# A change to a kernel

A Trainium2 kernel in raw Bass. Each change is traced through the code before it is run; then its result is given, and at the end why.

## The inputs

The reference program's inputs, by name, type and shape:

~~~text
x: float32 [8, 512, 256]
ctx_1024: float32 [8, 512, 256]
L0_xattn_Wq: float32 [256, 256]
L0_xattn_bq: float32 [256]
L0_xattn_Wk: float32 [256, 256]
L0_xattn_bk: float32 [256]
L0_xattn_Wv: float32 [256, 256]
L0_xattn_bv: float32 [256]
L0_xattn_Wo: float32 [256, 256]
L0_xattn_bo: float32 [256]
L0_ffn_W1: float32 [8, 1024, 256]
L0_ffn_b1: float32 [8, 1024]
L0_ffn_W2: float32 [8, 256, 1024]
L0_ffn_b2: float32 [8, 256]
~~~

## The kernel

This version passes the check below. Parts that the changes do not touch are left out, as marked.

~~~python
from contextlib import ExitStack
import concourse.bass as bass
from concourse import mybir
F32 = mybir.dt.float32
F32R = mybir.dt.float32r
ALU = mybir.AluOpType
ACT = mybir.ActivationFunctionType
AX = mybir.AxisListType
P = 128
B = 8
S = 512
D = 256
H = 16
HD = D // H
INTER = 1024
C = S // P
F = D // P
OC = INTER // P
QUADS = H // 4
UNITS = QUADS * 16
# ... lines 21 to 23 left out
SCALE = float(HD) ** -0.5
SLOTS = ((0, 0), (1, 0), (0, 1), (1, 1))
ZROW, MROW = 64, 96
# ... lines 27 to 32 stand in the diff
FIRST_ORDER = ((1, 0), (0, 0), (1, 1), (0, 1))
FIRST_BANKS = (0, 4, 1, 5)
# ... lines 35 to 37 left out
LAST_WO_UNITS, LAST_WO_BANKS = (59, 60, 61, 63), (4, 5, 6, 1)
LAST_SUMS_BANK, LAST_INV_BANK = 2, 3
LAST_YT_BANKS = (4, 5)
LAST_Z_BANKS = (0, 3, 7, 2)
def xattn_ffn(nc, x, ctxT, wqT, bq, wkT, bk, wvT, bv, woT, bo, w1, b1, w2T, b2, out):
    with ExitStack() as stack:
        def sb(name, shape, dt=F32):
            return stack.enter_context(nc.sbuf_tensor(name, shape, dt))
        def pb(name):
            return stack.enter_context(nc.psum_tensor(name, [P, S], F32))
        def sem(name):
            return stack.enter_context(nc.semaphore(name))
        ident = sb("ident", [P, P])
        ones = sb("ones", [P, P])
        pick = sb("pick", [P, 4, 2])
# ... lines 53 to 73 stand in the diff
        rstd = [sb(f"rstd{i}", [P, C]) for i in range(2)]
        shift = [sb(f"shift{i}", [P, C]) for i in range(2)]
        hi = sb("hi", [P, 2, 2, S], F32R)
        lo = sb("lo", [P, 2, 2, S], F32R)
        qs = sb("qs", [P, H, S], F32R)
        ks = sb("ks", [P, H, S], F32R)
        v_nat = sb("v_nat", [P, C, D])
# ... lines 81 to 84 left out
        probs = [sb(f"probs{i}", [P, 4, S]) for i in range(2)]
        even_ctx = sb("even_ctx", [P, S])
        even_sum = sb("even_sum", [P, S])
        pair_ctx = sb("pair_ctx", [P, S])
        odd_sum = sb("odd_sum", [P, S])
# ... lines 90 to 108 stand in the diff
        misc = [pb("misc0"), pb("misc1")]
        misc += st_bank + nat_bank + [pv_bank]
        const_qk = sem("const_qk")
        const_in = sem("const_in")
        x_loaded = sem("x_loaded")
        ctx_loaded = sem("ctx_loaded")
        ffn_loaded = sem("ffn_loaded")
        stacked = [sem(f"stacked{g}") for g in range(QUADS)]
# ... lines 117 to 120 left out
        stored = sem("stored")
# ... lines 122 to 124 left out
        act_set = sem("act_set")
# ... lines 126 to 130 left out
        qk_done = sem("qk_done")
        v_done = sem("v_done")
        wo_done = sem("wo_done")
        b2_done = sem("b2_done")
        yT_done = sem("yT_done")
        z_done = sem("z_done")
        w21_done = sem("w21_done")
        exp_done = sem("exp_done")
# ... lines 139 to 144 stand in the diff
        b2_ready = sem("b2_ready")
        w21_first = sem("w21_first")
        w21_ready = sem("w21_ready")
# ... lines 148 to 154 left out
        y_ready = sem("y_ready")
        out_ready = sem("out_ready")
        stat_done = [sem("xstat_done"), sem("ystat_done")]
        aggr_done = [sem("xaggr_done"), sem("yaggr_done")]
        root_step = [sem("xroot_step"), sem("yroot_step")]
        rstd_ready = [sem("xrstd_ready"), sem("yrstd_ready")]
# ... lines 161 to 167 stand in the diff
        b2_part_ready = sem("b2_part_ready")
# ... lines 169 to 173 left out
        last_attn = sem("last_attn")
# ... lines 175 to 181 stand in the diff
        def nat_of(n):
            return nat_bank[n % NATS if n < UNITS - 1 else 1]
        def nats_of(b, u, post, prep):
            if not post and FIRST_LEAD + 2 * u < u + LEAD:
                return [(b, FIRST_LEAD + 2 * u + i) for i in range(2)]
            n = u + LEAD
            if n < UNITS:
# ... lines 189 to 195 stand in the diff
        def wait_apart(eng, s, value):
            wait(eng, s, value)
            if not isinstance(value, int):
                eng.sem_inc(passed[eng.engine], 1)
        def turns(eng, turn):
# ... lines 201 to 204 left out
            turn(B - 2, True, True, False)
            turn(B - 1, True, False, False)
        block = stack.enter_context(nc.Block())
        @block.sync
        def _(sp):
            def load_x(b):
# ... lines 211 to 216 stand in the diff
                sp.dma_start(b1_in[:, :], b1[b].rearrange("(p o) -> p o", o=OC)).then_inc(ffn_loaded, 16)
                sp.dma_start(b2_in[:, :], b2[b].rearrange("(a d) -> a d", a=1)).then_inc(ffn_loaded, 16)
            def stack_quad(b, g, blocks_done=(3, 4)):
                wait_apart(sp, lo_ready, 4 * b + blocks_done[g // 2])
                wait_apart(sp, st_done, UNITS * (b - 1) + 16 * g + 16)
                rows = slice(64 * (g % 2), 64 * (g % 2) + 64)
                for s, halves in enumerate(SLOTS):
                    for which, dst in ((0, qs), (1, ks)):
                        src = (hi, lo)[halves[which]]
                        sp.dma_start(dst[16 * s:16 * s + 16, 4 * g:4 * g + 4, :].bitcast(F32),
                                     src[rows, which, g // 2, :].bitcast(F32)).then_inc(stacked[g], 16)
            def store_max(b, g):
                wait_apart(sp, max_ready, 4 * b + g + 1)
                wait_apart(sp, st_done, UNITS * (b - 1) + 16 * g + 16)
                for r, src in enumerate((max_hi, max_lo)):
                    dst = qs[MROW + r:MROW + r + 1, 4 * g:4 * g + 4, :].bitcast(F32)
                    sp.dma_start(dst.rearrange("a h (c t) -> a (h c) t", c=C),
                                 src[:, :].bitcast(F32)).then_inc(max_rows, 16)
# ... lines 235 to 241 stand in the diff
                wait_apart(sp, odd_copied, n + 1)
# ... lines 243 to 245 left out
            def save_inverse(b, pair):
                n = 2 * b + pair
# ... lines 248 to 259 left out
            def turn(b, post, prep, load):
# ... lines 261 to 263 left out
                store_max(b, 1)
                if post:
# ... lines 266 to 269 left out
                    load_ffn(b)
# ... lines 271 to 276 stand in the diff
                store_max(b, 3)
                if post:
# ... lines 279 to 318 stand in the diff
            sp.wait_ge(stored, 32 * B)
        @block.tensor
        def _(pe):
            mm = nc.tensor.matmul
# ... lines 323 to 338 left out
            def pv(b, n):
                g, kc = n // 4, n % 4
                if kc == 0:
                    wait(pe, v_stacked, 4 * b + g + 1)
                    pair = 2 * b + g // 2
                    if g % 2:
                        wait(pe, even_out, pair + 1)
                    else:
                        wait(pe, odd_out, pair)
                wait(pe, exp_done, UNITS * b + 4 * n + 4)
                for j in range(4):
                    last = mm(pv_bank[32 * j:32 * j + 32, :], vs[:, kc, 4 * g + j, :],
# ... lines 351 to 356 stand in the diff
                                               normed[:, c, f * P:(f + 1) * P], ident[:, :])
                last.then_inc(done, 1)
            def xT(b, f, bank):
                wait(pe, norm_ready[0], 4 * b + 4)
                transposeT(bank, f, xT_done)
            def yT(b, f, bank):
                wait(pe, norm_ready[1], 4 * b + 4)
                transposeT(bank, f, yT_done)
            def maxT(b, g, bank):
                wait(pe, max_done, UNITS * b + 16 * g + 16)
                nc.tensor.transpose(misc[bank][0:16, 0:P], neg_max[:, g % 2, :],
# ... lines 368 to 404 stand in the diff
                f, o = n // OC, n % OC
                if n == 0:
                    wait(pe, ffn_loaded, 64 * (b + 1))
                last = mm(misc[bank][:, 0:D], w1_in[:, o, f * P:(f + 1) * P], w2_in[:, o, :],
                          start=(o == 0), stop=(o == OC - 1))
                if o == OC - 1:
                    last.then_inc(w21_done, 1)
            def jobs(b, u, post, prep):
# ... lines 413 to 480 left out
                if u in W21_UNITS[1]:
                    n = W21_UNITS[1].index(u)
                    if n == 0:
                        wait(pe, out_ready, 2 * b - 1 if post else 0)
                        wait(pe, max_ready, 4 * b + 4)
                    w21_part(b, OC + n, 0)
                if not prep and u in LAST_WO_UNITS:
                    c = LAST_WO_UNITS.index(u)
                    if c == 0:
# ... lines 490 to 497 stand in the diff
                    maxT(b + 1, 0, 1)
            def turn(b, post, prep, load):
                for u in range(UNITS):
                    st(b, u)
                    for row, n in nats_of(b, u, post, prep):
                        nat(row, n)
                    if u % 4 == 2:
                        if u > 4:
                            pv(b, u // 4 - 1)
# ... lines 507 to 514 stand in the diff
            pe.wait_ge(pool_set, 3)
# ... lines 516 to 526 stand in the diff
            for n in range(OC):
# ... lines 528 to 539 left out
            pe.wait_ge(exp_done, UNITS * B)
            for c in range(C):
                last = mm(misc[LAST_SUMS_BANK][:, 8 * c:8 * c + 8], odd_sum[:, c * P:(c + 1) * P],
                          pick[:, :, :].rearrange("p j t -> p (j t)"), start=True, stop=True)
            last.then_inc(last_sums, 1)
            pe.wait_ge(last_recip, 1)
            for c in range(C):
                last = mm(misc[LAST_INV_BANK][:, c * P:(c + 1) * P],
                          even_sum[:, c * P:(c + 1) * P], ident[:, :], start=True, stop=True)
# ... lines 549 to 556 stand in the diff
            for c in range(C):
                mm(misc[LAST_Z_BANKS[c]][:, 0:D], ones[:, :], b2_part[:, 0, :], start=True, stop=False)
            pe.wait_ge(norm_ready[1], 4 * LAST + 2)
            pe.wait_ge(last_norm, 2)
            for f in range(F):
                transposeT(LAST_YT_BANKS[f], f, yT_done)
# ... lines 563 to 571 stand in the diff
            def exp(b, u):
# ... lines 573 to 576 left out
                act.activation(probs[kc % 2][:, j, :], st_bank[u % 2][:, :], ACT.Exp).then_inc(exp_done, 1)
            def xT_copy(b, f, bank):
# ... lines 579 to 590 stand in the diff
                for g in (2 * m, 2 * m + 1):
                    wait(act, stacked[g], 128 * b)
                act.activation(hi[:, which, m, :], misc[bank][:, :], ACT.Identity,
                               bias=bqk[:, which, m:m + 1]).then_inc(hi_ready, 1)
            def even_quad(b, pair):
                n = 2 * b + pair
                wait(act, pv_done, 16 * b + 8 * pair + 4)
                wait(act, odd_out, n)
                wait(act, sums_in, 32 * n)
                act.activation(even_sum[:, :], pv_bank[:, :], ACT.Copy).then_inc(even_out, 1)
            def mask_even(b, pair):
                n = 2 * b + pair
                wait(act, even_out, n + 1)
                act.activation(even_ctx[:, :], even_sum[:, :], ACT.Copy,
                               scale=half_lo[:, 0:1]).then_inc(even_masked, 1)
# ... lines 606 to 610 left out
            def normalise(which, b, src, c0, c1):
                wait(act, rstd_ready[which], b + 1)
                for c in range(c0, c1):
                    act.activation(normed[:, c, :], src[:, c, :], ACT.Identity, bias=shift[which][:, c:c + 1],
                                   scale=rstd[which][:, c:c + 1]).then_inc(norm_ready[which], 1)
            def b2_copy(b):
                wait(act, b2_done, b + 1)
                wait(act, yb_ready, b)
                act.activation(b2_all[:, :], misc[0][:, 0:D], ACT.Copy).then_inc(b2_ready, 1)
            def w21_copy_first(b):
                wait(act, w21_done, 2 * b + 1)
                wait(act, w21_ready, b)
                act.activation(w21_half[:, :], misc[1][:, 0:D], ACT.Copy).then_inc(w21_first, 1)
# ... lines 624 to 632 stand in the diff
                    if post:
# ... lines 634 to 637 left out
                    if prep:
                        if u == 6:
                            wait(act, xT_done, 2 * (b + 1))
                            wait(act, yT_done, 2 * (b - 1) if post else 0)
# ... lines 642 to 653 left out
                    if not prep and u == 57:
                        wait(act, sums_in, 32 * (2 * b + 1))
                        act.activation(odd_sum[:, :], even_sum[:, :], ACT.Copy,
                                       scale=half_hi[:, 0:1]).then_inc(last_even, 1)
                    if post:
                        if u == 32:
                            b2_copy(b - 1)
                        if u == 33:
                            wait(act, xT_done, 2 * (b + 2) if prep else 0)
                            wait(act, yT_done, 2 * (b - 1))
                        if u in (33, 34):
                            normalise(1, b - 1, y, 2 * (u - 33), 2 * (u - 33) + 2)
                        if u == 37:
                            yT_copy(b - 1, 0, 0, prep)
                    if u == 35:
                        odd_quad(b, 0)
                    if post and u == 38:
# ... lines 671 to 694 stand in the diff
                g = n // 16
# ... lines 696 to 700 left out
            def max_halves(b, g, bank):
                wait(dve, maxT_done, 4 * b + g + 1)
                wait(dve, max_rows, 32 * (4 * b + g))
                dve.tensor_copy(max_hi[:, :], misc[bank][0:16, 0:P]).then_inc(maxhi_ready, 1)
# ... lines 705 to 707 left out
            def statistics(which, b, src, c0, c1):
                wait(dve, aggr_done[which], 4 * b)
                for c in range(c0, c1):
                    dve.bn_stats(stats[which][:, c, :], src[:, c, :]).then_inc(stat_done[which], 1)
            def aggregate(which, b):
                wait(dve, stat_done[which], 4 * b + 4)
                wait_apart(dve, norm_ready[which], 4 * b)
                for c in range(C):
                    dve.bn_aggr(mean_var[which][:, c, :], stats[which][:, c, :]).then_inc(aggr_done[which], 1)
            def lo_half(b, i, bank, order=QK_ORDER):
                which, m = order[i]
                wait(dve, hi_ready, 4 * b + i + 1)
# ... lines 720 to 730 stand in the diff
                wait(dve, odd_copied, n + 1)
                wait(dve, even_masked, n + 1)
                wait(dve, attn_ready, n)
                dve.scalar_tensor_tensor(pair_ctx[:, :], pv_bank[:, :], half_hi[:, 0:1], even_ctx[:, :],
                                         ALU.mult, ALU.add).then_inc(odd_out, 1)
            def invert(b, pair):
                n = 2 * b + pair
                wait_apart(dve, sums_in, 32 * n + 32)
                wait_apart(dve, inv_saved, 32 * n)
                dve.reciprocal(inv_small[:, :], sums[:, :]).then_inc(recip_ready, 1)
# ... lines 741 to 760 stand in the diff
                        row_max(row, n)
                    u0, row = (0, b + 1) if not post else (None, None)
                    if u >= 56 and load:
                        u0, row = 56, b + 2
                    if u0 is not None:
                        if u == u0:
                            wait(dve, x_loaded, 16 * (row + 1))
                        if u in (u0, u0 + 1):
                            c = 2 * (u - u0)
                            statistics(0, row, x_in, c, c + 2)
                        if u == u0 + 2:
                            aggregate(0, row)
                    if post:
                        if u == 3:
                            odd_quad(b - 1, 1)
                        if u == 11:
# ... lines 777 to 784 stand in the diff
                    if u == 24:
                        max_halves(b, 2, 0)
                    if post:
                        if u in (26, 29):
                            half = (u - 26) // 3
                            y_half(b - 1, half, 1 - half)
# ... lines 791 to 796 left out
                    if post and u in (46, 50):
                        half = (u - 46) // 4
# ... lines 799 to 806 left out
            halves = ident[:, :].rearrange("p (j h d) -> p h j d", j=4, h=2)
            dve.tensor_reduce(half_lo[:, :], halves[:, 0], AX.XY, ALU.add).then_inc(dve_set, 1)
            dve.tensor_reduce(half_hi[:, :], halves[:, 1], AX.XY, ALU.add).then_inc(dve_set, 1)
            dve.wait_ge(x_loaded, 16)
            statistics(0, 0, x_in, 0, 4)
            aggregate(0, 0)
# ... lines 813 to 823 stand in the diff
                row_max(0, n)
# ... lines 825 to 827 left out
            dve.wait_ge(pv_done, 16 * B)
            dve.wait_ge(last_even, 1)
            dve.scalar_tensor_tensor(odd_sum[:, :], pv_bank[:, :], half_lo[:, 0:1], odd_sum[:, :],
                                     ALU.mult, ALU.add).then_inc(last_comb, 1)
            dve.wait_ge(even_masked, 2 * B)
            dve.wait_ge(attn_ready, 2 * LAST + 1)
            dve.scalar_tensor_tensor(pair_ctx[:, :], pv_bank[:, :], half_hi[:, 0:1], even_ctx[:, :],
                                     ALU.mult, ALU.add).then_inc(odd_out, 1)
            dve.wait_ge(last_sums, 1)
            dve.wait_ge(inv_saved, 32 * (2 * LAST + 1))
            dve.reciprocal(inv_small[:, :], misc[LAST_SUMS_BANK][:, 0:32]).then_inc(recip_ready, 1)
            dve.wait_ge(recip_ready, 2 * B)
            dve.tensor_copy(even_sum[:, :].rearrange("p (k i) -> p k i", i=HD),
                            inv_small[:, :].unsqueeze(2).to_broadcast([P, 32, HD])).then_inc(last_recip, 1)
# ... lines 842 to 856 stand in the diff
            aggregate(1, LAST)
            dve.wait_ge(rstd_ready[1], B)
            dve.wait_ge(yT_done, 2 * LAST)
# ... lines 860 to 872 stand in the diff
        def _(pool):
            def inverse_root(which, b):
                wait(pool, aggr_done[which], 4 * b + 4)
                wait_apart(pool, norm_ready[which], 4 * b)
                pool.tensor_scalar(var_eps[which][:, :], mean_var[which][:, :, 1], EPS, None,
                                   ALU.add).then_inc(root_step[which], 1)
                wait(pool, root_step[which], 3 * b + 1)
                pool.tensor_tensor(rstd[which][:, :], var_eps[which][:, :], neg_half[:, :],
                                   ALU.pow).then_inc(root_step[which], 1)
# ... lines 882 to 885 left out
                pool.tensor_scalar(shift[which][:, :], shift[which][:, :], -1.0, None,
                                   ALU.mult).then_inc(rstd_ready[which], 1)
# ... lines 888 to 894 left out
            def divide(b, pair):
# ... lines 896 to 931 stand in the diff
                if prep:
                    inverse_root(0, b + 1)
                if post:
                    v_stack(b, 3)
                    divide(b - 1, 1)
# ... lines 937 to 952 stand in the diff
            pool.affine_select(out=ident[:, :], in_=ident[:, :], compare_op=ALU.not_equal, fill=1.0, base=0,
# ... lines 954 to 962 left out
            pool.wait_ge(rows_set, 3)
# ... lines 964 to 972 stand in the diff
    import numpy as np
# ... lines 974 to 1003 left out
~~~

## The check

Each version is built for the chip and then run in the instruction-level simulator with its race detector on. The run must end, and the outputs must be finite and agree with the reference within bounds. A version can fail by a data race, a semaphore race, a deadlock, NaN or inf, wrong values, a read of memory that it has not written, or a refusal by the build. The simulator fills memory that was never written with NaN and refuses most reads of bytes that still belong to an earlier tile.

## Change 1, to the kernel above

~~~diff
--- before.py
+++ after.py
@@ -27,6 +27,9 @@
 KN, KS = MROW, MROW + 2
 NATS = 3
 LAST = B - 1
+B2_STEPS = 11
+WQ, WK, WV, WO = range(4)
+ATTN_SPLIT = 56
 QK_ORDER = ((1, 0), (1, 1), (0, 0), (0, 1))
 QK_UNITS = (8, 9, 15, 16, 17, 19, 20, 21)
 QK_BANKS = (0, 1, 0, 1)
@@ -53,21 +56,19 @@
         half_lo = sb("half_lo", [P, 1])
         half_hi = sb("half_hi", [P, 1])
         neg_half = sb("neg_half", [P, C])
-        wq_in = sb("wq_in", [P, F, D])
-        wq = sb("wq", [P, F, D])
-        wk = sb("wk", [P, F, D])
-        wv = sb("wv", [P, F, D])
-        wo = sb("wo", [P, F, D])
+        w_hi = sb("w_hi", [P, 4, F, D], F32R)
+        w_lo = sb("w_lo", [P, 4, F, D], F32R)
         bq_in = sb("bq_in", [P, 2])
         bqk = sb("bqk", [P, 2, 2])
-        bv_all = sb("bv_all", [P, 2, D])
+        bv_all = sb("bv_all", [P, 1, D])
         bo_all = sb("bo_all", [P, D])
         x_in = sb("x_in", [P, C, D])
-        x_bo_next = sb("x_bo_next", [P, C, D])
-        x_bo = sb("x_bo", [P, C, D])
+        ctx_hi = sb("ctx_hi", [P, F, S], F32R)
+        ctx_lo = sb("ctx_lo", [P, F, S], F32R)
         ctx_in = sb("ctx_in", [P, F, S])
         normed = sb("normed", [P, C, D])
-        normedT = sb("normedT", [P, F, S])
+        normedT_hi = sb("normedT_hi", [P, F, S], F32R)
+        normedT_lo = sb("normedT_lo", [P, F, S], F32R)
         stats = [sb(f"stats{i}", [P, C, 6]) for i in range(2)]
         mean_var = [sb(f"mean_var{i}", [P, C, 2]) for i in range(2)]
         var_eps = [sb(f"var_eps{i}", [P, C]) for i in range(2)]
@@ -90,19 +91,20 @@
         sums = sb("sums", [P, 32])
         inv_small = sb("inv_small", [P, 32])
         inv_sum = sb("inv_sum", [P, S])
-        attnT = sb("attnT", [P, 2, S])
+        attnT_hi = sb("attnT_hi", [P, 2, S], F32R)
+        attnT_lo = sb("attnT_lo", [P, 2, S], F32R)
         y = sb("y", [P, C, D])
-        y_b = sb("y_b", [P, C, D])
-        res = sb("res", [P, C, D])
         w1_in = sb("w1_in", [P, OC, D])
         w2_in = sb("w2_in", [P, OC, D])
         b1_in = sb("b1_in", [P, OC])
         b2_in = sb("b2_in", [1, D])
-        b2_part = sb("b2_part", [P, OC, D])
+        b2_part = sb("b2_part", [P, 5, D])
         b2_all = sb("b2_all", [P, D])
         w21_half = sb("w21_half", [P, D])
-        w21 = sb("w21", [P, F, D])
+        w21_hi = sb("w21_hi", [P, F, D], F32R)
+        w21_lo = sb("w21_lo", [P, F, D], F32R)
         inv_dram = nc.dram_tensor("inv_dram", (4, 2, S), F32, kind="Internal").ap()
+        w_in = probs[0][:, :, :].rearrange("p w (f d) -> p w f d", f=F)
         st_bank = [pb("st0"), pb("st1")]
         nat_bank = [pb(f"nat{i}") for i in range(NATS)]
         pv_bank = pb("pv")
@@ -139,6 +141,13 @@
         xT_ready = sem("xT_ready")
         yT_ready = sem("yT_ready")
         hi_ready = sem("hi_ready")
+        xT_hi = sem("xT_hi")
+        yT_hi = sem("yT_hi")
+        ctx_hi_ready = sem("ctx_hi_ready")
+        attn_hi_ready = sem("attn_hi_ready")
+        w21_hi_ready = sem("w21_hi_ready")
+        w_hi_ready = sem("w_hi_ready")
+        w_ready = sem("w_ready")
         even_out = sem("even_out")
         even_masked = sem("even_masked")
         odd_copied = sem("odd_copied")
@@ -161,7 +170,9 @@
         norm_ready = [sem("xnorm_ready"), sem("ynorm_ready")]
         v_stacked = sem("v_stacked")
         attn_ready = sem("attn_ready")
-        xbo_next_ready = sem("xbo_next_ready")
+        ctx_ready = sem("ctx_ready")
+        divided = sem("divided")
+        y_loaded = sem("y_loaded")
         xbo_ready = sem("xbo_ready")
         yb_ready = sem("yb_ready")
         b2_step = sem("b2_step")
@@ -175,7 +186,6 @@
         last_wo = sem("last_wo")
         last_y = sem("last_y")
         last_norm = sem("last_norm")
-        last_yT = sem("last_yT")
         last_z = sem("last_z")
         passed = {e.engine: sem(f"passed_{n}") for e, n in
                   ((nc.sync, "sp"), (nc.vector, "dve"), (nc.gpsimd, "pool"))}
@@ -189,7 +199,7 @@
                 return [(b, n)]
             return [(b + 1, n - UNITS)] if prep else []
         CONSTS_QK = 4 * 16
-        CONSTS = 5 * 16
+        CONSTS = 4 * 16
         def wait(eng, s, value):
             if not (isinstance(value, int) and value <= 0):
                 eng.wait_ge(s, value)
@@ -211,6 +221,9 @@
                 sp.dma_start(x_in[:, :, :], x[b].rearrange("(p c) d -> p c d", c=C)).then_inc(x_loaded, 16)
             def load_ctx(b):
                 sp.dma_start(ctx_in[:, :, :], ctxT[b].rearrange("f p s -> p f s")).then_inc(ctx_loaded, 16)
+            def load_y(b):
+                wait_apart(sp, stored, 32 * b)
+                sp.dma_start(y[:, :, :], x[b].rearrange("(p c) d -> p c d", c=C)).then_inc(y_loaded, 16)
             def load_ffn(b):
                 sp.dma_start(w1_in[:, :, :], w1[b].rearrange("(p o) d -> p o d", o=OC)).then_inc(ffn_loaded, 16)
                 sp.dma_start(w2_in[:, :, :], w2T[b].rearrange("(p o) d -> p o d", o=OC)).then_inc(ffn_loaded, 16)
@@ -235,7 +248,7 @@
             def store_out(b, half):
                 wait_apart(sp, out_ready, 2 * b + half + 1)
                 sp.dma_start(out[b].rearrange("(p c) d -> p c d", c=C)[:, 2 * half:2 * half + 2, :],
-                             res[:, 2 * half:2 * half + 2, :]).then_inc(stored, 16)
+                             y[:, 2 * half:2 * half + 2, :]).then_inc(stored, 16)
             def gather_sums(b, pair):
                 n = 2 * b + pair
                 wait_apart(sp, even_out, n + 1)
@@ -271,6 +284,12 @@
                 if prep:
                     stack_quad(b + 1, 0)
                 store_max(b, 2)
+                if load:
+                    wait_apart(sp, norm_ready[0], 4 * (b + 2))
+                    load_x(b + 2)
+                    wait_apart(sp, v_done, 2 * (b + 2))
+                    wait_apart(sp, qk_done, 4 * (b + 2))
+                    load_ctx(b + 2)
                 if prep:
                     stack_quad(b + 1, 1)
                 gather_sums(b, 0)
@@ -279,40 +298,34 @@
                     store_out(b - 1, 0)
                     store_out(b - 1, 1)
                 save_inverse(b, 0)
-                if load:
-                    wait_apart(sp, norm_ready[0], 4 * (b + 2))
-                    wait_apart(sp, xbo_next_ready, b + 2)
-                    load_x(b + 2)
                 spread_inverse(b, 0)
-                if load:
-                    wait_apart(sp, v_done, 2 * (b + 2))
-                    wait_apart(sp, qk_done, 4 * (b + 2))
-                    load_ctx(b + 2)
+                load_y(b)
                 if prep:
                     stack_quad(b + 1, 2)
                     store_max(b + 1, 0)
+            def load_w(which, src, done):
+                sp.dma_start(w_in[:, which], src.rearrange("(f p) d -> p f d", p=P)).then_inc(done, 16)
             load_x(0)
-            sp.dma_start(wk[:, :, :], wkT.rearrange("(f p) d -> p f d", p=P)).then_inc(const_qk, 16)
+            load_ctx(0)
+            load_w(WK, wkT, const_qk)
             sp.dma_start(bqk[:, 1, :], bk).then_inc(const_qk, 16)
-            load_ctx(0)
-            sp.dma_start(wq_in[:, :, :], wqT.rearrange("(f p) d -> p f d", p=P)).then_inc(const_qk, 16)
+            load_w(WQ, wqT, const_qk)
             sp.dma_start(bq_in[:, :], bq).then_inc(const_qk, 16)
-            sp.dma_start(wv[:, :, :], wvT.rearrange("(f p) d -> p f d", p=P)).then_inc(const_in, 16)
-            for i in range(2):
-                sp.dma_start(bv_all[:, i, :], bv.partition_broadcast(P)).then_inc(const_in, 16)
+            load_w(WV, wvT, const_in)
+            sp.dma_start(bv_all[:, 0, :], bv.partition_broadcast(P)).then_inc(const_in, 16)
             sp.dma_start(bo_all[:, :], bo.partition_broadcast(P)).then_inc(const_in, 16)
-            sp.dma_start(wo[:, :, :], woT.rearrange("(f p) d -> p f d", p=P)).then_inc(const_in, 16)
+            load_w(WO, woT, const_in)
             load_ffn(0)
-            for g in range(QUADS - 1):
+            for g in range(QUADS):
+                if g == 2:
+                    sp.wait_ge(norm_ready[0], 4)
+                    load_x(1)
+                    sp.wait_ge(v_done, 2)
+                    sp.wait_ge(qk_done, 4)
+                    load_ctx(1)
+                if g == 3:
+                    store_max(0, 0)
                 stack_quad(0, g, (2, 4))
-            store_max(0, 0)
-            stack_quad(0, QUADS - 1)
-            sp.wait_ge(norm_ready[0], 4)
-            sp.wait_ge(xbo_next_ready, 1)
-            load_x(1)
-            sp.wait_ge(v_done, 2)
-            sp.wait_ge(qk_done, 4)
-            load_ctx(1)
             turns(sp, turn)
             store_out(LAST, 0)
             store_out(LAST, 1)
@@ -351,6 +364,13 @@
                               probs[n % 2][:, j, :], start=(kc == 0), stop=(kc == 3),
                               tile_position=(0, 32 * j), skip_group_check=True)
                 last.then_inc(pv_done, 1)
+            def product(dst, left, right, start=True, stop=True):
+                for n, (i, j) in enumerate(((0, 0), (1, 0), (0, 1))):
+                    last = mm(dst, left[i], right[j], start=start and n == 0, stop=stop and n == 2)
+                return last
+            def halves(pair, *index):
+                return [t[index] for t in pair]
+            ALL = slice(None)
             def transposeT(bank, f, done):
                 for c in range(C):
                     last = nc.tensor.transpose(misc[bank][:, c * P:(c + 1) * P],
@@ -368,37 +388,42 @@
                                     ident[:, :]).then_inc(maxT_done, 1)
             def qk(b, i, bank, f, order=QK_ORDER):
                 which, m = order[i]
-                src, w = (normedT, wq) if which == 0 else (ctx_in, wk)
-                last = mm(misc[bank][:, :], w[:, f, m * P:(m + 1) * P], src[:, f, :],
-                          start=(f == 0), stop=(f == F - 1))
+                src, w = ((normedT_hi, normedT_lo), WQ) if which == 0 else ((ctx_hi, ctx_lo), WK)
+                last = product(misc[bank][:, :], halves((w_hi, w_lo), ALL, w, f, slice(m * P, (m + 1) * P)),
+                               halves(src, ALL, f, ALL), start=(f == 0), stop=(f == F - 1))
                 if f == F - 1:
                     last.then_inc(qk_done, 1)
             def v(b, c, bank):
                 if c == 0:
-                    wait(pe, ctx_loaded, 16 * (b + 1))
+                    wait(pe, ctx_ready, b + 1)
                 for f in range(F):
-                    last = mm(misc[bank][:, (c % 2) * D:(c % 2 + 1) * D], ctx_in[:, f, c * P:(c + 1) * P],
-                              wv[:, f, :], start=(f == 0), stop=(f == F - 1))
+                    last = product(misc[bank][:, (c % 2) * D:(c % 2 + 1) * D],
+                                   halves((ctx_hi, ctx_lo), ALL, f, slice(c * P, (c + 1) * P)),
+                                   halves((w_hi, w_lo), ALL, WV, f, ALL), start=(f == 0), stop=(f == F - 1))
                 if c % 2:
                     last.then_inc(v_done, 1)
+            def wo_part(dst, c, f):
+                return product(dst, halves((attnT_hi, attnT_lo), ALL, f, slice(c * P, (c + 1) * P)),
+                               halves((w_hi, w_lo), ALL, WO, f, ALL), start=(f == 0), stop=(f == F - 1))
             def wo_(b, c, bank):
                 if c == 0:
                     wait(pe, attn_ready, 2 * b + 2)
                 for f in range(F):
-                    last = mm(misc[bank][:, (c % 2) * D:(c % 2 + 1) * D], attnT[:, f, c * P:(c + 1) * P],
-                              wo[:, f, :], start=(f == 0), stop=(f == F - 1))
+                    last = wo_part(misc[bank][:, (c % 2) * D:(c % 2 + 1) * D], c, f)
                 if c % 2:
                     last.then_inc(wo_done, 1)
             def b2sum(b, bank):
                 wait(pe, b2_part_ready, b + 1)
                 mm(misc[bank][:, 0:D], ones[:, :], b2_part[:, 0, :], start=True, stop=True).then_inc(b2_done, 1)
+            def z_part(dst, c, f, start):
+                return product(dst, halves((normedT_hi, normedT_lo), ALL, f, slice(c * P, (c + 1) * P)),
+                               halves((w21_hi, w21_lo), ALL, f, ALL), start=start, stop=(f == F - 1))
             def z(b, c, bank):
                 if c == 0:
                     wait(pe, yT_ready, 2 * b + 2)
                     wait(pe, w21_ready, b + 1)
                 for f in range(F):
-                    last = mm(misc[bank][:, (c % 2) * D:(c % 2 + 1) * D], normedT[:, f, c * P:(c + 1) * P],
-                              w21[:, f, :], start=(f == 0), stop=(f == F - 1))
+                    last = z_part(misc[bank][:, (c % 2) * D:(c % 2 + 1) * D], c, f, f == 0)
                 if c % 2:
                     last.then_inc(z_done, 1)
             def w21_part(b, n, bank):
@@ -490,8 +515,7 @@
                         wait(pe, attn_ready, 2 * b + 1)
                         wait(pe, max_done, UNITS * B)
                         wait(pe, out_ready, 2 * b)
-                    mm(misc[LAST_WO_BANKS[c]][:, 0:D], attnT[:, 0, c * P:(c + 1) * P], wo[:, 0, :],
-                       start=True, stop=False)
+                    wo_part(misc[LAST_WO_BANKS[c]][:, 0:D], c, 0)
                 if u == 54 and prep:
                     wait(pe, out_ready, 2 * b if post else 0)
                     wait(pe, w21_first, b + 1)
@@ -507,8 +531,8 @@
                         elif post:
                             pv(b - 1, 15)
                     jobs(b, u, post, prep)
-            pe.wait_ge(const_qk, CONSTS_QK)
-            pe.wait_ge(ctx_loaded, 16)
+            pe.wait_ge(ctx_ready, 1)
+            pe.wait_ge(w_ready, 1)
             for i in (0,):
                 for f in range(F):
                     qk(0, i, FIRST_BANKS[i], f, FIRST_ORDER)
@@ -516,11 +540,11 @@
             xT(0, 0, 2)
             xT(0, 1, 3)
             pe.wait_ge(xT_ready, 2)
-            pe.wait_ge(act_set, 1)
+            pe.wait_ge(w_ready, 2)
             for i in (1, 2, 3):
                 for f in range(F):
                     qk(0, i, FIRST_BANKS[i], f, FIRST_ORDER)
-            pe.wait_ge(const_in, CONSTS)
+            pe.wait_ge(w_ready, 4)
             for c in range(C):
                 v(0, c, 6 + c // 2)
             pe.wait_ge(lo_ready, 4)
@@ -549,8 +573,7 @@
             last.then_inc(last_inv, 1)
             pe.wait_ge(last_attn, 1)
             for c in range(C):
-                mm(misc[LAST_WO_BANKS[c]][:, 0:D], attnT[:, 1, c * P:(c + 1) * P], wo[:, 1, :],
-                   start=False, stop=True).then_inc(last_wo, 1)
+                wo_part(misc[LAST_WO_BANKS[c]][:, 0:D], c, 1).then_inc(last_wo, 1)
             pe.wait_ge(b2_part_ready, B)
             pe.wait_ge(w21_ready, B)
             pe.wait_ge(odd_out, 2 * B)
@@ -563,9 +586,8 @@
             for c in range(C):
                 for f in range(F):
                     if c == 0:
-                        pe.wait_ge((yT_ready, last_yT)[f], (2 * LAST + 1, 1)[f])
-                    last = mm(misc[LAST_Z_BANKS[c]][:, 0:D], normedT[:, f, c * P:(c + 1) * P], w21[:, f, :],
-                              start=False, stop=(f == F - 1))
+                        pe.wait_ge(yT_ready, 2 * LAST + f + 1)
+                    last = z_part(misc[LAST_Z_BANKS[c]][:, 0:D], c, f, False)
                 last.then_inc(last_z, 1)
         @block.scalar
         def _(act):
@@ -579,12 +601,12 @@
                 wait(act, xT_done, 2 * b + f + 1)
                 wait(act, z_done, 2 * (b - 2))
                 wait(act, qk_done, 4 * b)
-                act.activation(normedT[:, f, :], misc[bank][:, :], ACT.Copy).then_inc(xT_ready, 1)
+                act.activation(normedT_hi[:, f, :], misc[bank][:, :], ACT.Copy).then_inc(xT_hi, 1)
             def yT_copy(b, f, bank, prep):
                 wait(act, yT_done, 2 * b + f + 1)
                 wait(act, qk_done, 4 * (b + 2) if prep else 0)
                 wait(act, z_done, 2 * b)
-                act.activation(normedT[:, f, :], misc[bank][:, :], ACT.Copy).then_inc(yT_ready, 1)
+                act.activation(normedT_hi[:, f, :], misc[bank][:, :], ACT.Copy).then_inc(yT_hi, 1)
             def hi_half(b, i, bank, order=QK_ORDER):
                 which, m = order[i]
                 wait(act, qk_done, 4 * b + i + 1)
@@ -624,9 +646,19 @@
             def w21_copy(b):
                 wait(act, z_done, 2 * b)
                 wait(act, w21_first, b + 1)
-                act.activation(w21[:, 0, :], w21_half[:, :], ACT.Copy)
+                act.activation(w21_hi[:, 0, :], w21_half[:, :], ACT.Copy).then_inc(w21_hi_ready, 1)
                 wait(act, w21_done, 2 * b + 2)
-                act.activation(w21[:, 1, :], misc[0][:, 0:D], ACT.Copy).then_inc(w21_ready, 1)
+                act.activation(w21_hi[:, 1, :], misc[0][:, 0:D], ACT.Copy).then_inc(w21_hi_ready, 1)
+            def ctx_split(b):
+                wait(act, ctx_loaded, 16 * (b + 1))
+                wait(act, v_done, 2 * b)
+                wait(act, qk_done, 4 * b)
+                act.activation(ctx_hi[:, :, :], ctx_in[:, :, :], ACT.Copy).then_inc(ctx_hi_ready, 1)
+            def attn_split(b, pair):
+                n = 2 * b + pair
+                wait(act, divided, n + 1)
+                wait(act, wo_done, 2 * b)
+                act.activation(attnT_hi[:, pair, :], pair_ctx[:, :], ACT.Copy).then_inc(attn_hi_ready, 1)
             def turn(b, post, prep, load):
                 for u in range(UNITS):
                     exp(b, u)
@@ -671,24 +703,39 @@
                         w21_copy_first(b)
                     if post and u == 41:
                         yT_copy(b - 1, 1, 1, prep)
+                    if post and u == 21:
+                        attn_split(b - 1, 1)
+                    if load and u == 43:
+                        ctx_split(b + 2)
+                    if u == ATTN_SPLIT:
+                        attn_split(b, 0)
             act.wait_ge(const_qk, CONSTS_QK)
-            act.activation(wq[:, :, :], wq_in[:, :, :], ACT.Copy, scale=SCALE).then_inc(act_set, 1)
+            act.activation(w_hi[:, WK], w_in[:, WK], ACT.Copy).then_inc(w_hi_ready, 1)
+            ctx_split(0)
+            act.activation(w_hi[:, WQ], w_in[:, WQ], ACT.Copy, scale=SCALE).then_inc(w_hi_ready, 1)
             act.activation(bqk[:, 0, :], bq_in[:, :], ACT.Copy, scale=SCALE).then_inc(act_set, 1)
-            act.wait_ge(x_loaded, 16)
             normalise(0, 0, x_in, 0, C)
+            act.wait_ge(act_set, 1)
             hi_half(0, 0, FIRST_BANKS[0], FIRST_ORDER)
             xT_copy(0, 0, 2)
             xT_copy(0, 1, 3)
-            act.wait_ge(act_set, 2)
+            act.wait_ge(const_in, CONSTS)
+            for w in (WV, WO):
+                act.activation(w_hi[:, w], w_in[:, w], ACT.Copy).then_inc(w_hi_ready, 1)
             for i in (1, 2, 3):
                 hi_half(0, i, FIRST_BANKS[i], FIRST_ORDER)
             w21_copy_first(0)
             act.wait_ge(dve_set, 4)
+            act.wait_ge(w_ready, 4)
+            act.wait_ge(ctx_loaded, 32)
+            ctx_split(1)
             turns(act, turn)
             w21_copy(LAST)
+            attn_split(LAST, 1)
             act.wait_ge(yT_done, 2 * LAST)
             normalise(1, LAST, y, 0, 2)
-            yT_copy(LAST, 0, LAST_YT_BANKS[0], False)
+            for f in range(F):
+                yT_copy(LAST, f, LAST_YT_BANKS[f], False)
         @block.vector
         def _(dve):
             def row_max(b, n):
@@ -720,11 +767,32 @@
                 dve.scalar_tensor_tensor(lo[:, which, m, :], misc[bank][:, :], bqk[:, which, m:m + 1],
                                          hi[:, which, m, :].bitcast(F32), ALU.add,
                                          ALU.subtract).then_inc(lo_ready, 1)
+            def rest(dst, src, hi_part, done):
+                dve.tensor_tensor(dst, src, hi_part.bitcast(F32), ALU.subtract).then_inc(done, 1)
+            def xT_rest(b, f, bank):
+                wait(dve, xT_hi, 2 * b + f + 1)
+                wait(dve, qk_done, 4 * b)
+                wait(dve, z_done, 2 * (b - 2))
+                rest(normedT_lo[:, f, :], misc[bank][:, :], normedT_hi[:, f, :], xT_ready)
+            def yT_rest(b, f, bank, prep):
+                wait(dve, yT_hi, 2 * b + f + 1)
+                wait(dve, qk_done, 4 * (b + 2) if prep else 0)
+                wait(dve, z_done, 2 * b)
+                rest(normedT_lo[:, f, :], misc[bank][:, :], normedT_hi[:, f, :], yT_ready)
+            def w21_rest(b):
+                wait(dve, w21_hi_ready, 2 * b + 2)
+                wait(dve, z_done, 2 * b)
+                dve.tensor_tensor(w21_lo[:, 0, :], w21_half[:, :], w21_hi[:, 0, :].bitcast(F32), ALU.subtract)
+                rest(w21_lo[:, 1, :], misc[0][:, 0:D], w21_hi[:, 1, :], w21_ready)
+            def w_rest(w):
+                wait(dve, w_hi_ready, (WK, WQ, WV, WO).index(w) + 1)
+                dve.scalar_tensor_tensor(w_lo[:, w], w_in[:, w], SCALE if w == WQ else 1.0,
+                                         w_hi[:, w].bitcast(F32), ALU.mult, ALU.subtract).then_inc(w_ready, 1)
             def v_copy(b, half, bank):
                 wait(dve, v_done, 2 * b + half + 1)
                 wait(dve, v_stacked, 4 * b)
                 dve.tensor_tensor(v_nat[:, 2 * half:2 * half + 2, :],
-                                  misc[bank][:, :].rearrange("p (c d) -> p c d", c=2), bv_all[:, :, :],
+                                  misc[bank][:, :].rearrange("p (c d) -> p c d", c=2), bv_all[:, :, :].to_broadcast([P, 2, D]),
                                   ALU.add).then_inc(v_ready, 1)
             def odd_quad(b, pair):
                 n = 2 * b + pair
@@ -741,20 +809,17 @@
             def y_half(b, half, bank):
                 wait(dve, wo_done, 2 * b + half + 1)
                 wait(dve, xbo_ready, b + 1)
-                wait(dve, yb_ready, b)
-                wait(dve, norm_ready[1], 4 * b)
                 dve.tensor_tensor(y[:, 2 * half:2 * half + 2, :],
                                   misc[bank][:, :].rearrange("p (c d) -> p c d", c=2),
-                                  x_bo[:, 2 * half:2 * half + 2, :], ALU.add).then_inc(y_ready, 1)
+                                  y[:, 2 * half:2 * half + 2, :], ALU.add).then_inc(y_ready, 1)
                 wait(dve, y_ready, 2 * b + half + 1)
                 statistics(1, b, y, 2 * half, 2 * half + 2)
             def out_half(b, half, bank):
                 wait(dve, z_done, 2 * b + half + 1)
                 wait(dve, yb_ready, b + 1)
-                wait(dve, stored, 32 * b)
-                dve.tensor_tensor(res[:, 2 * half:2 * half + 2, :],
+                dve.tensor_tensor(y[:, 2 * half:2 * half + 2, :],
                                   misc[bank][:, :].rearrange("p (c d) -> p c d", c=2),
-                                  y_b[:, 2 * half:2 * half + 2, :], ALU.add).then_inc(out_ready, 1)
+                                  y[:, 2 * half:2 * half + 2, :], ALU.add).then_inc(out_ready, 1)
             def turn(b, post, prep, load):
                 for u in range(UNITS):
                     for row, n in nats_of(b, u, post, prep):
@@ -777,8 +842,15 @@
                             invert(b - 1, 1)
                     if prep and u in (4, 6):
                         v_copy(b + 1, (u - 4) // 2, (6 - u) // 2)
+                    if post and u == 2:
+                        w21_rest(b - 1)
                     if u == 8:
                         max_halves(b, 1, 1)
+                    if prep and u in (13, 14):
+                        xT_rest(b + 1, u - 13, 14 - u)
+                    if post and u in (38, 42):
+                        f = (u - 38) // 4
+                        yT_rest(b - 1, f, f, prep)
                     if prep and u in HALF_UNITS:
                         i = HALF_UNITS.index(u)
                         lo_half(b + 1, i, QK_BANKS[i])
@@ -813,11 +885,18 @@
             dve.tensor_copy(pick[:, :, 0], halves[:, 1, :, 0])
             dve.tensor_copy(pick[:, :, 1], halves[:, 0, :, 0]).then_inc(dve_set, 1)
             dve.memset(ks[ZROW:MROW, 8:H, :].bitcast(F32), 0.0).then_inc(dve_set, 1)
-            dve.wait_ge(act_set, 2)
-            dve.wait_ge(const_qk, CONSTS_QK)
-            for i in range(4):
+            w_rest(WK)
+            dve.wait_ge(ctx_hi_ready, 1)
+            rest(ctx_lo[:, :, :], ctx_in[:, :, :], ctx_hi[:, :, :], ctx_ready)
+            w_rest(WQ)
+            dve.wait_ge(act_set, 1)
+            lo_half(0, 0, FIRST_BANKS[0], FIRST_ORDER)
+            for f in range(F):
+                xT_rest(0, f, 2 + f)
+            w_rest(WV)
+            w_rest(WO)
+            for i in (1, 2, 3):
                 lo_half(0, i, FIRST_BANKS[i], FIRST_ORDER)
-            dve.wait_ge(const_in, CONSTS)
             v_copy(0, 0, 6)
             v_copy(0, 1, 7)
             for n in range(FIRST_LEAD):
@@ -842,15 +921,15 @@
             dve.wait_ge(last_inv, 1)
             dve.wait_ge(odd_out, 2 * B)
             dve.wait_ge(wo_done, 2 * LAST)
-            dve.tensor_tensor(attnT[:, 1, :], pair_ctx[:, :], misc[LAST_INV_BANK][:, :],
-                              ALU.mult).then_inc(last_attn, 1)
+            dve.tensor_tensor(pair_ctx[:, :], pair_ctx[:, :], misc[LAST_INV_BANK][:, :],
+                              ALU.mult).then_inc(divided, 1)
+            dve.wait_ge(attn_hi_ready, 2 * B)
+            rest(attnT_lo[:, 1, :], pair_ctx[:, :], attnT_hi[:, 1, :], last_attn)
             dve.wait_ge(xbo_ready, B)
-            dve.wait_ge(yb_ready, LAST)
-            dve.wait_ge(norm_ready[1], 4 * LAST)
             dve.wait_ge(aggr_done[1], 4 * LAST)
             for c in range(C):
                 dve.wait_ge(last_wo, c + 1)
-                dve.tensor_tensor(y[:, c, :], misc[LAST_WO_BANKS[c]][:, 0:D], x_bo[:, c, :],
+                dve.tensor_tensor(y[:, c, :], misc[LAST_WO_BANKS[c]][:, 0:D], y[:, c, :],
                                   ALU.add).then_inc(last_y, 1)
                 dve.wait_ge(last_y, c + 1)
                 dve.bn_stats(stats[1][:, c, :], y[:, c, :]).then_inc(stat_done[1], 1)
@@ -860,13 +939,11 @@
             for c in (2, 3):
                 dve.tensor_scalar(normed[:, c, :], y[:, c, :], rstd[1][:, c:c + 1], shift[1][:, c:c + 1],
                                   ALU.mult, ALU.add).then_inc(last_norm, 1)
-            dve.wait_ge(yT_done, 2 * B)
-            dve.wait_ge(z_done, 2 * LAST)
-            dve.tensor_copy(normedT[:, 1, :], misc[LAST_YT_BANKS[1]][:, :]).then_inc(last_yT, 1)
-            dve.wait_ge(stored, 32 * LAST)
+            for f in range(F):
+                yT_rest(LAST, f, LAST_YT_BANKS[f], False)
             for c in range(C):
                 dve.wait_ge(last_z, c + 1)
-                last = dve.tensor_tensor(res[:, c, :], misc[LAST_Z_BANKS[c]][:, 0:D], y[:, c, :], ALU.add)
+                last = dve.tensor_tensor(y[:, c, :], misc[LAST_Z_BANKS[c]][:, 0:D], y[:, c, :], ALU.add)
                 if c % 2:
                     last.then_inc(out_ready, 1)
         @block.gpsimd
@@ -896,36 +973,45 @@
                 n = 2 * b + pair
                 wait(pool, inv_ready, 16 * n + 16)
                 wait(pool, odd_out, n + 1)
-                wait(pool, wo_done, 2 * b)
-                pool.tensor_tensor(attnT[:, pair, :], pair_ctx[:, :], inv_sum[:, :],
-                                   ALU.mult).then_inc(attn_ready, 1)
-            def keep_next(b):
-                wait(pool, x_loaded, 16 * (b + 1))
-                wait(pool, xbo_ready, b)
+                pool.tensor_tensor(pair_ctx[:, :], pair_ctx[:, :], inv_sum[:, :], ALU.mult).then_inc(divided, 1)
+            def attn_rest(b, pair):
+                n = 2 * b + pair
+                wait(pool, attn_hi_ready, n + 1)
+                pool.tensor_tensor(attnT_lo[:, pair, :], pair_ctx[:, :], attnT_hi[:, pair, :].bitcast(F32),
+                                   ALU.subtract).then_inc(attn_ready, 1)
+            def ctx_rest(b):
+                wait(pool, ctx_hi_ready, b + 1)
+                pool.tensor_tensor(ctx_lo[:, :, :], ctx_in[:, :, :], ctx_hi[:, :, :].bitcast(F32),
+                                   ALU.subtract).then_inc(ctx_ready, 1)
+            def add_bo(b):
+                wait(pool, y_loaded, 16 * (b + 1))
                 for c in range(C):
-                    last = pool.tensor_tensor(x_bo_next[:, c, :], x_in[:, c, :], bo_all[:, :], ALU.add)
-                last.then_inc(xbo_next_ready, 1)
-            def keep(b):
-                wait(pool, xbo_next_ready, b + 1)
-                wait_apart(pool, y_ready, 2 * b)
-                pool.tensor_copy(x_bo[:, :, :], x_bo_next[:, :, :]).then_inc(xbo_ready, 1)
+                    last = pool.tensor_tensor(y[:, c, :], y[:, c, :], bo_all[:, :], ALU.add)
+                last.then_inc(xbo_ready, 1)
             def add_b2(b):
-                wait(pool, y_ready, 2 * b + 2)
+                wait(pool, norm_ready[1], 4 * b + 4)
                 wait(pool, b2_ready, b + 1)
-                wait(pool, out_ready, 2 * b)
                 for c in range(C):
-                    last = pool.tensor_tensor(y_b[:, c, :], y[:, c, :], b2_all[:, :], ALU.add)
+                    last = pool.tensor_tensor(y[:, c, :], y[:, c, :], b2_all[:, :], ALU.add)
                 last.then_inc(yb_ready, 1)
             def b2_parts(b):
                 wait(pool, ffn_loaded, 64 * (b + 1))
                 wait(pool, b2_done, b)
-                pool.tensor_tensor(b2_part[:, :, :], w2_in[:, :, :], b1_in[:, :].unsqueeze(2).to_broadcast([P, OC, D]),
+                pool.tensor_tensor(b2_part[:, 0:4, :], w2_in[:, 0:4, :],
+                                   b1_in[:, 0:4].unsqueeze(2).to_broadcast([P, 4, D]),
                                    ALU.mult).then_inc(b2_step, 1)
-                for k, width in enumerate((4, 2, 1)):
-                    wait(pool, b2_step, 4 * b + k + 1)
+                for k in range(4):
+                    wait(pool, b2_step, B2_STEPS * b + 2 * k + 1)
+                    pool.tensor_tensor(b2_part[:, 4, :], w2_in[:, 4 + k, :],
+                                       b1_in[:, 4 + k:5 + k].to_broadcast([P, D]), ALU.mult).then_inc(b2_step, 1)
+                    wait(pool, b2_step, B2_STEPS * b + 2 * k + 2)
+                    pool.tensor_tensor(b2_part[:, k, :], b2_part[:, k, :], b2_part[:, 4, :],
+                                       ALU.add).then_inc(b2_step, 1)
+                for k, width in enumerate((2, 1)):
+                    wait(pool, b2_step, B2_STEPS * b + k + 9)
                     pool.tensor_tensor(b2_part[:, 0:width, :], b2_part[:, 0:width, :],
                                        b2_part[:, width:2 * width, :], ALU.add).then_inc(b2_step, 1)
-                wait(pool, b2_step, 4 * b + 4)
+                wait(pool, b2_step, B2_STEPS * b + B2_STEPS)
                 pool.tensor_tensor(b2_part[0:1, 0, :], b2_part[0:1, 0, :], b2_in[:, :],
                                    ALU.add).then_inc(b2_part_ready, 1)
             def turn(b, post, prep, load):
@@ -937,16 +1023,19 @@
                 if prep:
                     v_stack(b + 1, 0)
                 if post:
+                    attn_rest(b - 1, 1)
                     inverse_root(1, b - 1)
                     add_b2(b - 1)
-                keep(b)
                 if prep:
                     v_stack(b + 1, 1)
-                    keep_next(b + 1)
+                if load:
+                    ctx_rest(b + 2)
                 divide(b, 0)
                 b2_parts(b)
+                attn_rest(b, 0)
                 if prep:
                     v_stack(b + 1, 2)
+                add_bo(b)
             pool.memset(ident[:, :], 0.0).then_inc(pool_set, 1)
             pool.memset(neg_half[:, :], -0.5).then_inc(pool_set, 1)
             pool.wait_ge(pool_set, 1)
@@ -964,9 +1053,9 @@
             pool.memset(ks[MROW:KS, :, :].bitcast(F32), 1.0).then_inc(rows_set, 1)
             pool.wait_ge(rows_set, 4)
             pool.wait_ge(const_in, CONSTS)
-            keep_next(0)
             for g in range(QUADS):
                 v_stack(0, g)
+            ctx_rest(1)
             turns(pool, turn)
             inverse_root(1, LAST)
 def kernel(**inputs):
~~~

### Trace

1. Hunks in diff order.
- Constants B2_STEPS, WQ..WO, ATTN_SPLIT.
- Buffers: weights, ctx, normedT, attnT and w21 become F32R hi/lo pairs; x_bo, x_bo_next, y_b and res go; b2_part has 5 rows; w_in is a view of probs[0].
- Semaphores: *_hi, ctx_ready, divided, y_loaded, w_ready and w21_hi_ready added; xbo_next_ready and last_yT dropped; CONSTS = 64.
- SP: load_y; store_out from y; x/ctx loads moved earlier; new prologue order.
- PE: product() of three matmuls in qk, v, wo, z.
- ACT: ctx_split, attn_split, w21_copy into w21_hi, tail.
- DVE: rest, xT_rest, yT_rest, w21_rest, w_rest, in-place y, prologue, tail.
- Pool: in-place divide, attn_rest, ctx_rest, add_bo, in-place add_b2, longer b2_parts.

2. Space, bytes per partition. Removed: 10240 (five weights) + 16384 (x_bo, x_bo_next, y_b, res) + 8192 (normedT, attnT) + 2048 (w21) + 8192 (b2_part) + 2048 (bv_all) = 47104. Added: 16384 (w) + 8192 (ctx) + 8192 (normedT) + 8192 (attnT) + 4096 (w21) + 5120 + 1024 = 51200. Growth is 4096. Printed buffers: small ones and biases about 3.8 KB, w 16384, x_in/ctx_in/normed 12288, ctx pair 8192, normedT pair 8192, hi/lo 16384, qs/ks 65536, v_nat 4096, probs 16384, four context buffers 8192, inv_sum 2048, attnT pair 8192, y 4096, w1/w2 16384, b2 buffers 7168, w21 set 5120: about 202450. Lines 81 to 84 hold vs and the max buffers, about 9.3 KB if vs is 32 wide. The sum is about 211.8 KB of decimal bytes against about 212,800 (the Trainium skill's SBUF page: about 208 KiB usable on trn2). Close, but it fits on that estimate; lines 81 to 84 are left out.

3. Does w_in survive until its readers finish? probs[0] is first written by exp in turn 0. ACT runs `act.wait_ge(w_ready, 4)` before `turns(act, turn)`, and w_ready counts the four DVE w_rest operations, each behind its w_hi_ready. Closed.

4. Prologue counts. const_qk: WK, bqk, WQ, bq_in = 64. const_in: WV, bv, bo, WO = 64. w_hi_ready order is WK, WQ, WV, WO, matching `(WK, WQ, WV, WO).index(w) + 1`. DVE reads bv_all after w_rest(WV), which follows ACT's const_in wait. PE needs ctx_ready 1 and w_ready 1, then xT_ready 2, w_ready 2, w_ready 4. DVE reaches each after ACT: WK, ctx, WQ, bqk, hi_half 0, xT 0/1. hi_half 0 needs qk_done 1, which PE gives after w_ready 1. No cycle there.

5. SP at g == 2 waits v_done 2 and qk_done 4 before `load_ctx(1)`. v(0) followed ctx_ready 1, so both readers of ctx_in are finished. ctx_split(1) also waits for v_done 2, so Pool's increment of ctx_ready to 2 comes after DVE's to 1: no mixed wait. In turn b, ctx_rest(b+2) likewise waits ctx_hi_ready b+3. Closed.

6. b2_parts: 1 + 4*2 + 2 = 11 increments per row. Waits inside: 1, 2, 3, ..., 8 in the k loop, then 9, 10, and 11 at the end. For b = 1 the base is 11. Rows 4..7 fold into rows 0..3, then 2, then 1. Correct sum. The wait that guards load_ffn's overwrite of w2_in is among left-out lines and is not guessed at.

7. y in place. load_y(b) waits stored 32*b; add_bo waits y_loaded 16*(b+1); y_half waits xbo_ready b+1; add_b2 waits norm_ready[1] at 4*b+4, after ACT read y; out_half waits yb_ready b+1; the stores wait out_ready. For row 0, 3 and 7 each stage has a wait on the previous one. Closed.

8. pair_ctx: divide gives divided n+1; ACT attn_split waits it and wo_done 2*b; Pool attn_rest waits attn_hi_ready n+1 and raises attn_ready; the next odd_quad waits attn_ready n. At the end, DVE raises divided to 16, ACT attn_split(LAST, 1) raises attn_hi_ready to 16, DVE waits 2*B = 16. Count agrees.

9. product(): (0,0), (1,0), (0,1), start only on the first, stop only on the last, gated by f. wo_part with f = 0 opens the group and f = 1 closes it. z_part with start False continues the F32 b2 matmul in the bank. Arithmetic holds.

10. w21. Before the change, `act.activation(w21[:, 1, :], ...).then_inc(w21_ready, 1)` raised w21_ready for every row, LAST included, because the ACT tail calls `w21_copy(LAST)`. Now both copies raise w21_hi_ready, and w21_ready is raised only by `rest(w21_lo[:, 1, :], misc[0][:, 0:D], w21_hi[:, 1, :], w21_ready)` inside w21_rest. Who calls w21_rest, and for which rows?

11. The only call is `if post and u == 2: w21_rest(b - 1)`. turn(0) has post false; the last turn is `turn(B - 1, True, False, False)`, b = 7, calling w21_rest(6). Trips: b = 1 gives row 0 (w21_ready 1), b = 4 gives row 3 (4), b = 7 gives row 6 (7). Is row 7 served in the DVE tail? The tail's hunks add yT_rest(LAST, f, ...) and the attnT_lo rest, with no w21_rest(LAST). Lines 825 to 827 are left out, but they are unchanged lines from a version in which w21_rest did not exist. The hunk offsets (842 to 921 and 860 to 939, both 79) leave no room for another insertion. w21_ready stops at 7.

12. PE's tail executes `pe.wait_ge(w21_ready, B)`, that is 8. It stays there. Behind it stand the b2 matmuls into LAST_Z_BANKS and the yT transposes, so yT_done never reaches 2*B; ACT waits in yT_copy(LAST, ...), DVE in yT_rest(LAST, ...), SP in store_out(LAST, 0). w21_lo for row 7 would also be stale, but the wait is met first.

13. Remaining places: within turns, w21_ready keeps its meaning as the last read of misc[0] and w21_half; w21_copy_first(b) waits w21_ready b, reached at DVE unit 2 of turn b, so b = 7 needs 7 and gets it. xT_rest at 13/14 and yT_rest at 38/42 wait on the ACT copies of the same bank, so ACT and DVE do not read it together.

14. Weighing: the missing increment is certain on every schedule. Space and the unseen load_ffn guard are only possible concerns. The forecast is that the run goes through all eight turns and then stops for ever with PE waiting for w21_ready at 8 against 7.

Verdict before the run: it deadlocks (chance of passing: 3 in 100).

### Result

The version deadlocked.

~~~text
DeadlockException: Deadlock detected!
simulate(): machine quiescent with 5 timeline(s) still parked — deadlock:
  The program has branches, so an instruction said to be still to come may never run.
  Core 0: PE is stuck at I-3501 (EventSemaphore, just before kernel.py:581): w21_ready (Sem146) is 7 and must be >= 8. Everything found on this core that adds to it has run; DVE I-6116 (TensorTensor, kernel.py:771) is the last in program order.
  Core 0: DVE is stuck at I-6292 (EventSemaphore, just before kernel.py:771): yT_hi (Sem135) is 14 and must be >= 15. ACT I-4880 (Activation, kernel.py:609) would add 1, but comes 1 instruction after I-4879, where ACT is stuck; 1 more instruction would add to it.
  Core 0: PL is stuck at I-6817 (EventSemaphore, just after kernel.py:963): barrier_Pool_Activation_PE_DVE_SP_gather (Sem96) is 0 and must be >= 4. SP I-6814 (Drain, just after kernel.py:250) would add 1, but comes 3 instructions after I-652, where SP is stuck; 3 more instructions would add to it.
  Core 0: SP is stuck at I-652 (DMACopy, kernel.py:250): out_ready (Sem155) is 14 and must be >= 15. DVE I-6300 (TensorTensor, kernel.py:946) would add 1, but comes 5 instructions after I-6292, where DVE is stuck; 1 more instruction would add to it.
  Core 0: ACT is stuck at I-4879 (EventSemaphore, just before kernel.py:609): yT_done (Sem127) is 14 and must be >= 15. PE I-3511 (Matmult, kernel.py:376) would add 1, but comes 9 instructions after I-3501, where PE is stuck; 1 more instruction would add to it.
~~~

## Trying a fix

Steps 10 to 12 found it: the message's PE wait, `w21_ready` 7 against 8, lacks the increment of `w21_rest(LAST)`, which nothing calls. ACT, DVE and SP wait behind PE. The DVE tail needs that call before `yT_rest`, the first DVE wait depending on PE passing.

~~~diff
--- before.py
+++ after.py
@@ -926,4 +926,5 @@
             dve.wait_ge(attn_hi_ready, 2 * B)
             rest(attnT_lo[:, 1, :], pair_ctx[:, :], attnT_hi[:, 1, :], last_attn)
+            w21_rest(LAST)
             dve.wait_ge(xbo_ready, B)
             dve.wait_ge(aggr_done[1], 4 * LAST)
~~~

The call raises `w21_ready` to 8 and fills `w21_lo` for row 7. Its waits, `w21_hi_ready` 16 and `z_done` 14, are met without the DVE tail, since ACT runs `w21_copy(LAST)` before `attn_split(LAST, 1)`. PE writes bank 0 only after the new read. No buffer or semaphore is added. The final products and the output comparison were not reached before, so a hidden fault there remains possible. Chance of passing: 85 in 100.

The patched version passed the check.

The pass confirms that the missing call was the whole fault that the check met, and the added forecast risks, the final products and the output comparison, are settled; the patched version was not run on a chip. The patch cures the fault and gives up no part of the change. The DVE already waited for `attn_hi_ready` at `2 * B`, which ACT raises after `w21_copy(LAST)`, so the call's wait on ACT orders nothing new. The try's sentence that PE writes bank 0 only after the new read rests in part on left-out lines 413 to 480, which hold other PE work of the last turn; the pass bears it out for the simulator only.

## Why change 1 failed

The rule, that a semaphore wait needs increments that add up to its value, comes from the code and the message. Before the change, the increment sat inside `w21_copy`, so ACT's existing tail call `w21_copy(LAST)` also served the last row. A chip would hang too: the Trainium skill's page "Debugging Trainium Hangs" names unsatisfiable semaphore waits as a cause.

The trace in hindsight. Steps 10 to 12 decided it, and they hold. Step 11 argued around left-out lines 825 to 827; its "79" is recounted, since 921 - 842 and 939 - 860 both give it, and the message bears the step out. Step 2 rested on left-out lines 81 to 84 and an estimate; the build settles that the space suffices. Step 6 left the `load_ffn` guard open, on left-out lines; the pass of the patched version settles it for the simulator only.

To carry over. When a semaphore's increments move to another helper, count that helper's calls for every row, the last row's tail included, against the largest value waited for.
